# DLRM tower: one fewer one-hot table, merged index load, relocated layer-2 PSUM output, reordered PE and DVE schedule

A Trainium2 kernel in raw Bass, reviewed for correctness before it was run.

## The reference

~~~python
import numpy as np
import jax
import jax.numpy as jnp
def _softmax(x, axis=-1):
    return jax.nn.softmax(x, axis=axis)
def _gelu(x):
    return jax.nn.gelu(x, approximate=True)
def _silu(x):
    return jax.nn.silu(x)
def _sigmoid(x):
    return jax.nn.sigmoid(x)
def _layernorm(x, axis=-1, eps=1e-05):
    m = jnp.mean(x, axis=axis, keepdims=True)
    v = jnp.var(x, axis=axis, keepdims=True)
    return (x - m) / jnp.sqrt(v + eps)
def _scatter_add(tgt, idx, src, axis=0):
    return tgt.at[idx].add(src)
def _segment_sum(src, seg, n):
    return jax.ops.segment_sum(src, seg, n)
kernel_name = 'mk_dlrm_tower_d1_rec_r8_3512b1'
def setup_inputs(seed: int=0):
    np.random.seed(seed)
    _w = jnp.asarray
    def _rec_inputs():
        import jax
        import jax.numpy as jnp
        _tk = jax.random.key(seed)
        ids = jnp.stack([jax.random.randint(jax.random.fold_in(_tk, 200 + f), (512,), 0, v, jnp.int32) for f, v in enumerate([125000, 1250, 1000, 12500, 12500, 1250, 1000, 1000, 1000, 1250, 1000, 1000, 1250, 1250, 1000, 1250, 12500, 12500, 1000, 1000, 12500, 1250, 1250, 1000, 1250, 1000])], axis=1)
        tbl_0 = 0.05 * jax.random.normal(jax.random.fold_in(_tk, 500 + 0), (125000, 128), jnp.float32)
        tbl_1 = 0.05 * jax.random.normal(jax.random.fold_in(_tk, 500 + 1), (1250, 128), jnp.float32)
        tbl_2 = 0.05 * jax.random.normal(jax.random.fold_in(_tk, 500 + 2), (1000, 128), jnp.float32)
        tbl_3 = 0.05 * jax.random.normal(jax.random.fold_in(_tk, 500 + 3), (12500, 128), jnp.float32)
        tbl_4 = 0.05 * jax.random.normal(jax.random.fold_in(_tk, 500 + 4), (12500, 128), jnp.float32)
        tbl_5 = 0.05 * jax.random.normal(jax.random.fold_in(_tk, 500 + 5), (1250, 128), jnp.float32)
        tbl_6 = 0.05 * jax.random.normal(jax.random.fold_in(_tk, 500 + 6), (1000, 128), jnp.float32)
        tbl_7 = 0.05 * jax.random.normal(jax.random.fold_in(_tk, 500 + 7), (1000, 128), jnp.float32)
        tbl_8 = 0.05 * jax.random.normal(jax.random.fold_in(_tk, 500 + 8), (1000, 128), jnp.float32)
        tbl_9 = 0.05 * jax.random.normal(jax.random.fold_in(_tk, 500 + 9), (1250, 128), jnp.float32)
        tbl_10 = 0.05 * jax.random.normal(jax.random.fold_in(_tk, 500 + 10), (1000, 128), jnp.float32)
        tbl_11 = 0.05 * jax.random.normal(jax.random.fold_in(_tk, 500 + 11), (1000, 128), jnp.float32)
        tbl_12 = 0.05 * jax.random.normal(jax.random.fold_in(_tk, 500 + 12), (1250, 128), jnp.float32)
        tbl_13 = 0.05 * jax.random.normal(jax.random.fold_in(_tk, 500 + 13), (1250, 128), jnp.float32)
        tbl_14 = 0.05 * jax.random.normal(jax.random.fold_in(_tk, 500 + 14), (1000, 128), jnp.float32)
        tbl_15 = 0.05 * jax.random.normal(jax.random.fold_in(_tk, 500 + 15), (1250, 128), jnp.float32)
        tbl_16 = 0.05 * jax.random.normal(jax.random.fold_in(_tk, 500 + 16), (12500, 128), jnp.float32)
        tbl_17 = 0.05 * jax.random.normal(jax.random.fold_in(_tk, 500 + 17), (12500, 128), jnp.float32)
        tbl_18 = 0.05 * jax.random.normal(jax.random.fold_in(_tk, 500 + 18), (1000, 128), jnp.float32)
        tbl_19 = 0.05 * jax.random.normal(jax.random.fold_in(_tk, 500 + 19), (1000, 128), jnp.float32)
        tbl_20 = 0.05 * jax.random.normal(jax.random.fold_in(_tk, 500 + 20), (12500, 128), jnp.float32)
        tbl_21 = 0.05 * jax.random.normal(jax.random.fold_in(_tk, 500 + 21), (1250, 128), jnp.float32)
        tbl_22 = 0.05 * jax.random.normal(jax.random.fold_in(_tk, 500 + 22), (1250, 128), jnp.float32)
        tbl_23 = 0.05 * jax.random.normal(jax.random.fold_in(_tk, 500 + 23), (1000, 128), jnp.float32)
        tbl_24 = 0.05 * jax.random.normal(jax.random.fold_in(_tk, 500 + 24), (1250, 128), jnp.float32)
        tbl_25 = 0.05 * jax.random.normal(jax.random.fold_in(_tk, 500 + 25), (1000, 128), jnp.float32)
        _rk = jax.random.fold_in(_tk, 7)
        r_dense_features = -0.000292821 + 1.00034 * jax.random.normal(jax.random.fold_in(_rk, 101), (512, 128), jnp.float32)
        W_top1 = 0.0405887 * jax.random.normal(jax.random.fold_in(_tk, 801), (607, 512), jnp.float32)
        W_top2 = 0.0441942 * jax.random.normal(jax.random.fold_in(_tk, 802), (512, 256), jnp.float32)
        W_top3 = 0.0625 * jax.random.normal(jax.random.fold_in(_tk, 803), (256, 1), jnp.float32)
        b_top1 = jnp.zeros((512,), jnp.float32)
        b_top2 = jnp.zeros((256,), jnp.float32)
        return (r_dense_features, ids, tbl_0, tbl_1, tbl_2, tbl_3, tbl_4, tbl_5, tbl_6, tbl_7, tbl_8, tbl_9, tbl_10, tbl_11, tbl_12, tbl_13, tbl_14, tbl_15, tbl_16, tbl_17, tbl_18, tbl_19, tbl_20, tbl_21, tbl_22, tbl_23, tbl_24, tbl_25, W_top1, b_top1, W_top2, b_top2, W_top3)
    r_dense_features, ids, tbl_0, tbl_1, tbl_2, tbl_3, tbl_4, tbl_5, tbl_6, tbl_7, tbl_8, tbl_9, tbl_10, tbl_11, tbl_12, tbl_13, tbl_14, tbl_15, tbl_16, tbl_17, tbl_18, tbl_19, tbl_20, tbl_21, tbl_22, tbl_23, tbl_24, tbl_25, W_top1, b_top1, W_top2, b_top2, W_top3 = _rec_inputs()
    def _L0_rec_setup():
        import jax, jax.numpy as jnp
        import numpy as np
        F = 26
        _TRIU_I, _TRIU_J = np.triu_indices(F + 1, k=1)
        key = jax.random.key(seed)
        k1, k2 = jax.random.split(key)
        B, D = (4096, 128)
        dense_features = jax.random.normal(k1, (B, D), dtype=jnp.float32)
        sparse_features = jax.random.normal(k2, (B, F, D), dtype=jnp.float32)
        return {'dense_features': dense_features, 'sparse_features': sparse_features}
    _L0_rec_all = _L0_rec_setup()
    _L0_rec_in = {k: v for k, v in _L0_rec_all.items() if k in ()}
    del _L0_rec_all
    return {'r_dense_features': r_dense_features, 'ids': ids, 'tbl_0': tbl_0, 'tbl_1': tbl_1, 'tbl_2': tbl_2, 'tbl_3': tbl_3, 'tbl_4': tbl_4, 'tbl_5': tbl_5, 'tbl_6': tbl_6, 'tbl_7': tbl_7, 'tbl_8': tbl_8, 'tbl_9': tbl_9, 'tbl_10': tbl_10, 'tbl_11': tbl_11, 'tbl_12': tbl_12, 'tbl_13': tbl_13, 'tbl_14': tbl_14, 'tbl_15': tbl_15, 'tbl_16': tbl_16, 'tbl_17': tbl_17, 'tbl_18': tbl_18, 'tbl_19': tbl_19, 'tbl_20': tbl_20, 'tbl_21': tbl_21, 'tbl_22': tbl_22, 'tbl_23': tbl_23, 'tbl_24': tbl_24, 'tbl_25': tbl_25, 'W_top1': W_top1, 'b_top1': b_top1, 'W_top2': W_top2, 'b_top2': b_top2, 'W_top3': W_top3}
def reference(r_dense_features, ids, tbl_0, tbl_1, tbl_2, tbl_3, tbl_4, tbl_5, tbl_6, tbl_7, tbl_8, tbl_9, tbl_10, tbl_11, tbl_12, tbl_13, tbl_14, tbl_15, tbl_16, tbl_17, tbl_18, tbl_19, tbl_20, tbl_21, tbl_22, tbl_23, tbl_24, tbl_25, W_top1, b_top1, W_top2, b_top2, W_top3):
    import jax
    import jax.numpy as jnp
    def _L0_rec_ref(dense_features, sparse_features):
        import jax, jax.numpy as jnp
        import numpy as np
        F = 26
        _TRIU_I, _TRIU_J = np.triu_indices(F + 1, k=1)
        combined = jnp.concatenate([dense_features[:, None, :], sparse_features], axis=1)
        interactions = jnp.einsum('bfd,bgd->bfg', combined, combined)
        interactions_flat = interactions[:, _TRIU_I, _TRIU_J]
        return jnp.concatenate([dense_features, interactions_flat], axis=1)
    e = jnp.stack([tbl_0[ids[:, 0]], tbl_1[ids[:, 1]], tbl_2[ids[:, 2]], tbl_3[ids[:, 3]], tbl_4[ids[:, 4]], tbl_5[ids[:, 5]], tbl_6[ids[:, 6]], tbl_7[ids[:, 7]], tbl_8[ids[:, 8]], tbl_9[ids[:, 9]], tbl_10[ids[:, 10]], tbl_11[ids[:, 11]], tbl_12[ids[:, 12]], tbl_13[ids[:, 13]], tbl_14[ids[:, 14]], tbl_15[ids[:, 15]], tbl_16[ids[:, 16]], tbl_17[ids[:, 17]], tbl_18[ids[:, 18]], tbl_19[ids[:, 19]], tbl_20[ids[:, 20]], tbl_21[ids[:, 21]], tbl_22[ids[:, 22]], tbl_23[ids[:, 23]], tbl_24[ids[:, 24]], tbl_25[ids[:, 25]]], axis=1)
    z = _L0_rec_ref(r_dense_features, e)
    z = z.reshape(z.shape[0], -1)
    h = jnp.concatenate([z, r_dense_features], axis=1)
    h = jnp.maximum(h @ W_top1 + b_top1, 0.0)
    h = jnp.maximum(h @ W_top2 + b_top2, 0.0)
    y = h @ W_top3
    return y
_drawn_inputs = setup_inputs
def setup_inputs(seed=0):
    import zlib
    import numpy as np
    out = dict(_drawn_inputs(seed))
    spreads = {'b_top1': (0.0, 0.1), 'b_top2': (0.0, 0.1)}
    factors = {}
    for name, (base, spread) in spreads.items():
        noise = np.random.default_rng([zlib.crc32(name.encode()), seed]).standard_normal(out[name].shape)
        drawn = base * np.exp(spread * noise) if base else spread * noise
        out[name] = jnp.asarray(drawn.astype(out[name].dtype))
    for name, factor in factors.items():
        out[name] = (out[name] * factor).astype(out[name].dtype)
    return out
~~~

## The kernel before

This version passed the check below.

~~~python
from contextlib import ExitStack
import concourse.bass as bass
from concourse import mybir
F32 = mybir.dt.float32
F32R = mybir.dt.float32r
I32 = mybir.dt.int32
ALU = mybir.AluOpType
ACT = mybir.ActivationFunctionType
P = 128
D = 128
BATCH = 512
BLOCKS = BATCH // P
TABLES = 26
SLOTS = TABLES + 1
PAD = 32
Q = 4
LOW = 3
CHUNKS = (SLOTS - LOW) // Q
assert CHUNKS * Q == SLOTS - LOW and SLOTS + LOW - 1 <= PAD
GCOLS = SLOTS
HID1, HID2 = 512, 256
NC1 = HID1 // P
SELECTED = (2, 6, 7, 8, 10, 11, 14)
GATHERED = tuple(t for t in range(TABLES) if t not in SELECTED)
SEL = len(SELECTED)
EARLY = SEL + 1
SEL_ROWS = 1024
KSEL = SEL_ROWS // P
K_DVE = KSEL - 1
NG = len(GATHERED)
QUARTERS = 4
QS = P // QUARTERS
PER_TILE = QS // Q
TILES = QUARTERS
PER_DMA = P // QS
REST = NG % PER_DMA
def gather_plan():
    whole = NG - REST
    plan = []
    for quarter in range(QUARTERS):
        s = quarter * QS
        gathers = []
        if quarter == 0 and REST % 2:
            gathers.append((NG - 1, 1, s, P))
        if quarter % 2 == 0 and REST >= 2:
            gathers.append((whole, 2, s, 2 * QS))
        gathers += [(t, PER_DMA, s, QS) for t in range(0, whole, PER_DMA)]
        first = (len(gathers) + 1) // 2
        plan += [gathers[:first], gathers[first:]]
    return plan
def merged(gathers):
    out = []
    for m, (t, n, s, ns) in enumerate(gathers):
        if out and out[-1][3:] == (n, s, ns) and out[-1][2] + n * out[-1][1] == t:
            out[-1] = (out[-1][0], out[-1][1] + 1, *out[-1][2:])
        else:
            out.append((m, 1, t, n, s, ns))
    return out
PLAN = gather_plan()
NGRP = len(PLAN)
assert NGRP == 2 * QUARTERS and max(map(len, PLAN)) <= 4
HALF_GRPS = QUARTERS
GATHERS = sum(len(group) for group in PLAN)
FIRST_GATHER = [sum(len(group) for group in PLAN[:i]) for i in range(NGRP)]
def build(nc, ids_d, base_d, sel_ids_d, row_id_d, ident_d, dense_t_d, sel_tbl_d, tables_d,
          w1_pairs_d, w1_dense_d, b1_d, w2_d, b2_d, w3_d, y_d):
    ctx = ExitStack()
    with ctx:
        def sb(name, shape, dt=F32):
            return ctx.enter_context(nc.sbuf_tensor(name, shape, dt))
        def ps(name, shape):
            return ctx.enter_context(nc.psum_tensor(name, shape, F32))
        def sem(name):
            return ctx.enter_context(nc.semaphore(name))
        ids = sb("ids", [P, BLOCKS * GATHERS], I32)
        base = sb("base", [P, BLOCKS * GATHERS], I32)
        idx = sb("idx", [P, BLOCKS * GATHERS], I32)
        sel_ids = sb("sel_ids", [P, SEL, BATCH], I32)
        row_id = sb("row_id", [P, KSEL])
        ident = sb("ident", [P, P])
        sel_tbl = [sb(f"sel_tbl{i}", [P, KSEL, D]) for i in range(SEL)]
        tbl_hi = [sb(f"tbl_hi{i}", [P, KSEL, D], F32R) for i in range(2)]
        tbl_lo = [sb(f"tbl_lo{i}", [P, KSEL, D], F32R) for i in range(2)]
        onehot = [sb(f"onehot{i}", [P, KSEL, BATCH], F32R) for i in range(2)]
        early = sb("early", [P, EARLY, BATCH])
        rows = sb("rows", [P, GATHERS, D])
        feat_t = sb("feat_t", [P, P, PAD])
        pairs = sb("pairs", [P, CHUNKS, P])
        w1_pairs = sb("w1_pairs", [P, CHUNKS, HID1])
        w1_dense2 = sb("w1_dense2", [P, 2, HID1])
        w1_dense = sb("w1_dense", [P, HID1])
        b1 = sb("b1", [P, NC1])
        w2 = sb("w2", [P, NC1, HID2])
        b2 = sb("b2", [P, HID2])
        w3 = sb("w3", [P, HID2])
        hid1_t = sb("hid1_t", [P, NC1, P])
        hid2 = sb("hid2", [P, HID2])
        hid2_w3 = sb("hid2_w3", [P, HID2])
        distance = sb("distance", [P, BATCH])
        y = sb("y", [P, BLOCKS])
        ps_tr = [ps(f"ps_tr{i}", [P, 4, P]) for i in range(2)]
        ps_gram = [ps(f"ps_gram{i}", [P, 2, 512]) for i in range(2)]
        ps_l1 = [ps(f"ps_l1{i}", [P, 2, 256]) for i in range(2)]
        ps_sel = [ps_gram[i // 2][:, i % 2, :] for i in range(4)]
        ps_l2 = ps_gram[0][:, 0, 0:HID2]
        ids_in = sem("ids_in")
        idx_ready = sem("idx_ready")
        row_id_in = sem("row_id_in")
        sel_ids_in = [sem(f"sel_ids_in{i}") for i in range(2)]
        sel_tbl_in = [sem(f"sel_tbl_in{i}") for i in range(SEL)]
        ident_in = sem("ident_in")
        dense_in = sem("dense_in")
        w1_dense_in = sem("w1_dense_in")
        w1_in = sem("w1_in")
        w2_in = sem("w2_in")
        b1_in = sem("b1_in")
        w3_in = sem("w3_in")
        rows_in = [sem(f"rows_in{i}") for i in range(NGRP)]
        low_slots = sem("low_slots")
        pairs_zero = sem("pairs_zero")
        below_dve = sem("below_dve")
        below_act = sem("below_act")
        hid2_biased = sem("hid2_biased")
        distance_done = sem("distance_done")
        w1_dense_sum = sem("w1_dense_sum")
        hi_done = sem("hi_done")
        lo_done = sem("lo_done")
        onehot_dve = sem("onehot_dve")
        onehot_act = sem("onehot_act")
        sel_done = sem("sel_done")
        early_psum = sem("early_psum")
        early_feat = sem("early_feat")
        tr_done = sem("tr_done")
        feat_dve = sem("feat_dve")
        feat_act = sem("feat_act")
        gram_done = sem("gram_done")
        pairs_dve = sem("pairs_dve")
        pairs_act = sem("pairs_act")
        l1_done = sem("l1_done")
        hid1_act = sem("hid1_act")
        hid1_dve = sem("hid1_dve")
        l2_done = sem("l2_done")
        y_done = sem("y_done")
        out_done = sem("out_done")
        block = ctx.enter_context(nc.Block())
        def pairs_out(engine, copy, tile, quads, below, below_count):
            src = ps_gram[tile % 2][:, :, 0:PER_TILE // 2 * Q * GCOLS].rearrange(
                "p h (n j g) -> p h n j g", n=PER_TILE // 2, j=Q)
            own = src[:, :, :, :, LOW:SLOTS].rearrange("p h n j (k q) -> p h n j k q", q=Q)
            dst = pairs[:, :, tile * QS:(tile + 1) * QS].rearrange("p k (h n j) -> p h n j k", h=2, j=Q)
            for j in quads:
                last = copy(dst[96:128, :, :, j, CHUNKS - 2:CHUNKS], src[32 * j:32 * j + 32, :, :, j, 0:2])
            last.then_inc(below, 1)
            for q in range(Q):
                if q == Q - 1:
                    engine.wait_ge(below, below_count)
                for j in quads:
                    last = copy(dst[32 * q:32 * q + SLOTS, :, :, j, :],
                                own[32 * j:32 * j + SLOTS, :, :, j, :, q])
            return last
        @block.sync
        def _(sp):
            sp.dma_start(ids[:], ids_d).then_inc(ids_in, 16)
            sp.dma_start(base[:], base_d).then_inc(ids_in, 16)
            sp.dma_start(sel_ids[:, 0, :], sel_ids_d[0, :].partition_broadcast(P)).then_inc(sel_ids_in[0], 16)
            sp.dma_start(row_id[:], row_id_d).then_inc(row_id_in, 16)
            sp.dma_start(sel_tbl[0][:], sel_tbl_d[0]).then_inc(sel_tbl_in[0], 16)
            sp.dma_start(sel_ids[:, 1:SEL, :].rearrange("p t b -> p (t b)"),
                         sel_ids_d[1:SEL, :].rearrange("t b -> (t b)").partition_broadcast(P)
                         ).then_inc(sel_ids_in[1], 16)
            for i in range(1, SEL):
                sp.dma_start(sel_tbl[i][:], sel_tbl_d[i]).then_inc(sel_tbl_in[i], 16)
            sp.dma_start(early[:, 0, :], dense_t_d).then_inc(dense_in, 16)
            sp.dma_start(ident[:], ident_d).then_inc(ident_in, 16)
            sp.dma_start(w1_dense2[:], w1_dense_d).then_inc(w1_dense_in, 16)
            sp.dma_start(w1_pairs[:], w1_pairs_d).then_inc(w1_in, 16)
            sp.dma_start(b1[:], b1_d).then_inc(b1_in, 16)
            sp.dma_start(w2[:], w2_d).then_inc(w2_in, 16)
            sp.dma_start(b2[:], b2_d.partition_broadcast(P)).then_inc(w3_in, 16)
            sp.dma_start(w3[:], w3_d.partition_broadcast(P)).then_inc(w3_in, 16)
            sp.wait_ge(y_done, BLOCKS)
            sp.dma_start(y_d, y[:]).then_inc(out_done, 16)
            sp.wait_ge(out_done, 16)
        def feat_out(copy, i):
            for m, count, t0, n, s0, ns in merged(PLAN[i]):
                g = EARLY + t0
                last = copy(feat_t[:, s0:s0 + ns, g:g + n * count].rearrange("d s f -> d f s"),
                            ps_tr[i % 2][:, m:m + count, :].rearrange("d m (f s) -> d (m f) s", f=n))
            return last
        @block.gpsimd
        def _(pool):
            pool.wait_ge(ids_in, 32)
            nc.gpsimd.tensor_tensor(idx[:], ids[:], base[:], ALU.add).then_inc(idx_ready, 1)
            pool.wait_ge(idx_ready, 1)
            for c in range(BLOCKS):
                for i, gathers in enumerate(PLAN):
                    if c >= 1:
                        pool.wait_ge(tr_done, (c - 1) * NGRP + i + 1)
                    for n in range(FIRST_GATHER[i], FIRST_GATHER[i] + len(gathers)):
                        col = c * GATHERS + n
                        pool.indirect_dma_start(
                            out=rows[:, n, :], out_offset=None, in_=tables_d,
                            in_offset=bass.IndirectOffsetOnAxis(ap=idx[:, col:col + 1], axis=0),
                        ).then_inc(rows_in[i], 16)
        @block.tensor
        def _(pe):
            def transposes(c, quarter):
                for i in (2 * quarter, 2 * quarter + 1):
                    pe.wait_ge(rows_in[i], (c + 1) * (16 * len(PLAN[i])))
                    if i % 2 == 0:
                        pe.wait_ge(feat_dve, c * HALF_GRPS + (1 + quarter))
                    elif quarter >= 1:
                        pe.wait_ge(feat_act, c * HALF_GRPS + quarter)
                    for m in range(len(PLAN[i])):
                        last = nc.tensor.transpose(ps_tr[i % 2][:, m, :], rows[:, FIRST_GATHER[i] + m, :], ident[:])
                    last.then_inc(tr_done, 1)
            def gram(c, tile):
                pe.wait_ge(feat_dve, c * HALF_GRPS + (tile + 2))
                pe.wait_ge(feat_act, c * HALF_GRPS + (tile + 1))
                if tile == 0:
                    pe.wait_ge(early_feat, c + 1)
                if tile >= 2:
                    pe.wait_ge(pairs_dve, c * TILES + (tile - 1))
                    pe.wait_ge(pairs_act, c * TILES + (tile - 1))
                for n in range(PER_TILE):
                    s = tile * QS + n * Q
                    half, m = divmod(n, PER_TILE // 2)
                    last = nc.tensor.matmul(
                        ps_gram[tile % 2][:, half, m * Q * GCOLS:(m + 1) * Q * GCOLS],
                        feat_t[:, s:s + Q, :].rearrange("d s f -> d (s f)"),
                        feat_t[:, s:s + Q, 0:GCOLS], start=True, stop=True)
                last.then_inc(gram_done, 1)
            def hidden1_dense(c):
                for h in range(NC1):
                    nc.tensor.matmul(ps_l1[h // 2][:, h % 2, 0:P], w1_dense[:, h * P:(h + 1) * P],
                                     early[:, 0, bass.ts(c, P)], start=(h % 2 == 0), stop=False,
                                     skip_group_check=True)
            def hidden1_pairs(c):
                pe.wait_ge(pairs_dve, (c + 1) * TILES)
                pe.wait_ge(pairs_act, (c + 1) * TILES)
                for h in range(NC1):
                    for k in range(CHUNKS):
                        last = nc.tensor.matmul(ps_l1[h // 2][:, h % 2, 0:P], w1_pairs[:, k, h * P:(h + 1) * P],
                                                pairs[:, k, :], start=False, stop=(k == CHUNKS - 1),
                                                skip_group_check=True)
                    if h % 2 == 1:
                        last.then_inc(l1_done, 1)
            def hidden2(c):
                for h in range(NC1):
                    if h == 0:
                        pe.wait_ge(hid1_act, c + 1)
                    if h == 2:
                        pe.wait_ge(hid1_dve, c + 1)
                    last = nc.tensor.matmul(ps_l2, hid1_t[:, h, :], w2[:, h, :], start=(h == 0), stop=(h == NC1 - 1))
                last.then_inc(l2_done, 1)
            for i in range(SEL):
                pe.wait_ge(hi_done, i + 1)
                if i >= 4:
                    pe.wait_ge(sel_done, i - 3)
                for k in range(KSEL):
                    if k < K_DVE:
                        pe.wait_ge(onehot_dve, i * K_DVE + k + 1)
                    else:
                        pe.wait_ge(onehot_act, i * (KSEL - K_DVE) + k - K_DVE + 1)
                    nc.tensor.matmul(ps_sel[i % 4], tbl_hi[i % 2][:, k, :], onehot[i % 2][:, k, :],
                                     start=(k == 0), stop=False)
                pe.wait_ge(lo_done, i + 1)
                for k in range(KSEL):
                    last = nc.tensor.matmul(ps_sel[i % 4], tbl_lo[i % 2][:, k, :], onehot[i % 2][:, k, :],
                                            start=False, stop=(k == KSEL - 1))
                last.then_inc(early_psum, 1)
            pe.wait_ge(ident_in, 16)
            pe.wait_ge(dense_in, 16)
            pe.wait_ge(w1_dense_sum, 1)
            pe.wait_ge(w1_in, 16)
            pe.wait_ge(w2_in, 16)
            def second_half(c):
                transposes(c, 2)
                gram(c, 1)
                gram(c, 2)
                transposes(c, 3)
                hidden1_dense(c)
                gram(c, 3)
            transposes(0, 0)
            transposes(0, 1)
            gram(0, 0)
            with pe.Fori(0, BLOCKS - 1) as c:
                second_half(c)
                transposes(c + 1, 0)
                hidden1_pairs(c)
                transposes(c + 1, 1)
                hidden2(c)
                pe.wait_ge(y_done, c + 1)
                gram(c + 1, 0)
            second_half(BLOCKS - 1)
            hidden1_pairs(BLOCKS - 1)
            hidden2(BLOCKS - 1)
        @block.scalar
        def _(act):
            for i in range(SEL):
                act.wait_ge(sel_tbl_in[i], 16)
                if i >= 2:
                    act.wait_ge(early_psum, i - 1)
                nc.scalar.copy(tbl_hi[i % 2][:], sel_tbl[i][:]).then_inc(hi_done, 1)
                act.wait_ge(row_id_in, 16)
                act.wait_ge(sel_ids_in[min(i, 1)], 16)
                for k in range(K_DVE, KSEL):
                    n = i * (KSEL - K_DVE) + k - K_DVE
                    if n >= 1:
                        act.wait_ge(onehot_act, n)
                    nc.scalar.activation(distance[:], sel_ids[:, i, :], ACT.Abs, bias=row_id[:, k:k + 1],
                                         scale=-1.0).then_inc(distance_done, 1)
                    act.wait_ge(distance_done, n + 1)
                    nc.scalar.activation(onehot[i % 2][:, k, :], distance[:], ACT.Relu, bias=1.0,
                                         scale=-1.0).then_inc(onehot_act, 1)
                if i >= 1:
                    act.wait_ge(early_psum, i)
                    nc.scalar.copy(early[:, i, :], ps_sel[(i - 1) % 4]).then_inc(sel_done, 1)
            act.wait_ge(early_psum, SEL)
            nc.scalar.copy(early[:, SEL, :], ps_sel[(SEL - 1) % 4]).then_inc(sel_done, 1)
            act.wait_ge(sel_done, SEL)
            act.wait_ge(dense_in, 16)
            act.wait_ge(b1_in, 16)
            def early_slots(c):
                nc.scalar.copy(feat_t[:, :, SLOTS:SLOTS + LOW - 1].rearrange("d s f -> d f s"),
                               early[:, 1:LOW, bass.ts(c, P)])
                nc.scalar.copy(feat_t[:, :, 0:EARLY].rearrange("d s f -> d f s"),
                               early[:, :, bass.ts(c, P)]).then_inc(early_feat, 1)
            def gathered_slots(c, quarter):
                for i in (2 * quarter, 2 * quarter + 1):
                    if i % 2 == 1:
                        act.wait_ge(tr_done, c * NGRP + (i + 1))
                        feat_out(nc.scalar.copy, i).then_inc(feat_act, 1)
            def interactions(c, tile):
                act.wait_ge(gram_done, c * TILES + (tile + 1))
                pairs_out(act, nc.scalar.copy, tile, (0, 1), below_act, c * TILES + (tile + 1)).then_inc(pairs_act, 1)
            def second_half(c):
                gathered_slots(c, 2)
                interactions(c, 1)
                gathered_slots(c, 3)
                interactions(c, 2)
                interactions(c, 3)
            def hidden1(c):
                act.wait_ge(l1_done, c * 2 + 1)
                for h in range(2):
                    last = nc.scalar.activation(hid1_t[:, h, :], ps_l1[0][:, h, 0:P], ACT.Relu, bias=b1[:, h:h + 1])
                last.then_inc(hid1_act, 1)
            act.wait_ge(pairs_zero, 1)
            act.wait_ge(feat_dve, 1)
            early_slots(0)
            gathered_slots(0, 0)
            gathered_slots(0, 1)
            interactions(0, 0)
            with act.Fori(0, BLOCKS - 1) as c:
                second_half(c)
                early_slots(c + 1)
                gathered_slots(c + 1, 0)
                hidden1(c)
                gathered_slots(c + 1, 1)
                interactions(c + 1, 0)
            second_half(BLOCKS - 1)
            hidden1(BLOCKS - 1)
        @block.vector
        def _(dve):
            dve.wait_ge(row_id_in, 16)
            for i in range(SEL):
                dve.wait_ge(sel_ids_in[min(i, 1)], 16)
                if i >= 2:
                    dve.wait_ge(early_psum, i - 1)
                for k in range(K_DVE):
                    nc.vector.tensor_scalar(onehot[i % 2][:, k, :], sel_ids[:, i, :], row_id[:, k:k + 1],
                                            None, ALU.is_equal).then_inc(onehot_dve, 1)
                dve.wait_ge(hi_done, i + 1)
                nc.vector.tensor_tensor(tbl_lo[i % 2][:], sel_tbl[i][:], tbl_hi[i % 2][:].bitcast(F32),
                                        ALU.subtract).then_inc(lo_done, 1)
            nc.vector.memset(feat_t[:, :, SLOTS + LOW - 1:PAD], 0.0).then_inc(feat_dve, 1)
            nc.vector.memset(pairs[:], 0.0).then_inc(pairs_zero, 1)
            dve.wait_ge(pairs_zero, 1)
            dve.wait_ge(w1_dense_in, 16)
            nc.vector.tensor_tensor(w1_dense[:], w1_dense2[:, 0, :], w1_dense2[:, 1, :],
                                    ALU.add).then_inc(w1_dense_sum, 1)
            dve.wait_ge(b1_in, 16)
            dve.wait_ge(w3_in, 32)
            def gathered_slots(c, quarter):
                for i in (2 * quarter, 2 * quarter + 1):
                    if i % 2 == 0:
                        dve.wait_ge(tr_done, c * NGRP + (i + 1))
                        feat_out(nc.vector.tensor_copy, i).then_inc(feat_dve, 1)
            def interactions(c, tile):
                dve.wait_ge(gram_done, c * TILES + (tile + 1))
                pairs_out(dve, nc.vector.tensor_copy, tile, (2, 3), below_dve, c * TILES + (tile + 1)).then_inc(pairs_dve, 1)
            def second_half(c):
                gathered_slots(c, 2)
                interactions(c, 1)
                gathered_slots(c, 3)
                interactions(c, 2)
                interactions(c, 3)
            def hidden1(c):
                dve.wait_ge(l1_done, c * 2 + 2)
                for h in range(2, 4):
                    last = nc.vector.tensor_scalar(hid1_t[:, h, :], ps_l1[1][:, h % 2, 0:P], b1[:, h:h + 1], 0.0,
                                                   ALU.add, ALU.max)
                last.then_inc(hid1_dve, 1)
            def output(c):
                dve.wait_ge(l2_done, c + 1)
                nc.vector.tensor_tensor(hid2[:], ps_l2, b2[:], ALU.add).then_inc(hid2_biased, 1)
                dve.wait_ge(hid2_biased, c + 1)
                nc.vector.scalar_tensor_tensor(out=hid2_w3[:], in0=hid2[:], scalar=0.0, in1=w3[:], op0=ALU.max,
                                               op1=ALU.mult, accum_out=y[:, bass.ts(c, 1)]).then_inc(y_done, 1)
            gathered_slots(0, 0)
            gathered_slots(0, 1)
            interactions(0, 0)
            with dve.Fori(0, BLOCKS - 1) as c:
                second_half(c)
                gathered_slots(c + 1, 0)
                hidden1(c)
                gathered_slots(c + 1, 1)
                output(c)
                interactions(c + 1, 0)
            second_half(BLOCKS - 1)
            hidden1(BLOCKS - 1)
            output(BLOCKS - 1)
def kernel(**inputs):
    import numpy as np
    import concourse.bacc as bacc
    from concourse.bass_utils import run_bass_kernel_spmd
    nc = bacc.Bacc("TRN2", target_bir_lowering=False, num_devices=1)
    arrays = {}
    def give(name, a):
        name = "in_" + name
        arrays[name] = np.ascontiguousarray(a)
        return nc.dram_tensor(name, arrays[name].shape, mybir.dt.from_np(arrays[name].dtype),
                              kind="ExternalInput").ap()
    ids = np.asarray(inputs["ids"])
    dense = np.asarray(inputs["r_dense_features"])
    w1 = np.asarray(inputs["W_top1"])
    slot_feature = [0] + [1 + t for t in SELECTED] + [1 + t for t in GATHERED]
    tri_i, tri_j = np.triu_indices(SLOTS, k=1)
    pair_row = {(int(i), int(j)): D + n for n, (i, j) in enumerate(zip(tri_i, tri_j))}
    w1_pairs = np.zeros((P, CHUNKS, HID1), w1.dtype)
    places = {(f, g): (PAD * ((g - LOW) % Q) + f, (g - LOW) // Q) for g in range(LOW, SLOTS) for f in range(g)}
    for f in range(LOW - 1):
        for g in range(f + 1, LOW):
            places[f, g] = (PAD * (Q - 1) + SLOTS + g - 1, CHUNKS - 2 + f)
    for (f, g), (row, chunk) in places.items():
        i, j = sorted((slot_feature[f], slot_feature[g]))
        w1_pairs[row, chunk] = w1[pair_row[i, j]]
    sel_tbl = np.zeros((SEL, SEL_ROWS, D), np.float32)
    for n, t in enumerate(SELECTED):
        sel_tbl[n, :inputs[f"tbl_{t}"].shape[0]] = np.asarray(inputs[f"tbl_{t}"])
    tbl_rows = [inputs[f"tbl_{t}"].shape[0] for t in GATHERED]
    first_row = np.concatenate([[0], np.cumsum(tbl_rows)[:-1]]).astype(np.int32)
    ids_cols, base_cols = [], []
    for c in range(BLOCKS):
        for gathers in PLAN:
            for t0, n, s0, ns in gathers:
                samples = slice(c * P + s0, c * P + s0 + ns)
                ids_cols.append(np.concatenate([ids[samples, GATHERED[t]] for t in range(t0, t0 + n)]))
                base_cols.append(np.repeat(first_row[t0:t0 + n], ns))
    args = [
        give("ids", np.stack(ids_cols, axis=1)),
        give("base", np.stack(base_cols, axis=1)),
        give("sel_ids", ids[:, list(SELECTED)].T),
        give("row_id", np.arange(SEL_ROWS, dtype=np.float32).reshape(P, KSEL)),
        give("ident", np.eye(P, dtype=np.float32)),
        give("dense_t", dense.T),
        give("sel_tbl", sel_tbl.reshape(SEL, P, KSEL, D)),
        give("tables", np.concatenate([np.asarray(inputs[f"tbl_{t}"]) for t in GATHERED])),
        give("w1_pairs", w1_pairs),
        give("w1_dense", np.stack([w1[:D], w1[-D:]], axis=1)),
        give("b1", np.asarray(inputs["b_top1"]).reshape(NC1, P).T),
        give("w2", np.asarray(inputs["W_top2"]).reshape(NC1, P, HID2).transpose(1, 0, 2)),
        give("b2", np.asarray(inputs["b_top2"])),
        give("w3", np.asarray(inputs["W_top3"]).reshape(HID2)),
    ]
    y = nc.dram_tensor("out_y", (P, BLOCKS), F32, kind="ExternalOutput").ap()
    build(nc, *args, y)
    result = run_bass_kernel_spmd(nc, [arrays], core_ids=[0])
    return np.asarray(result.results[0]["out_y"]).T.reshape(BATCH, 1)
~~~

## The change

The change moves table 14 from the one-hot path to the indirect gathers, so the 20 gathered tables divide evenly into five gathers per quarter. It loads ids, bases and row numbers in one DMA and derives `row_id` with a converting copy. It places `ps_l2` in `ps_gram[1]`, so that `gram(c + 1, 0)` need not wait for the output step. It also starts the first transposes during the last one-hot table, splits transposes by group and reorders the PE loop to keep the tensor engine busy.

~~~diff
--- before.py
+++ after.py
@@ -19,9 +19,9 @@
 assert CHUNKS * Q == SLOTS - LOW and SLOTS + LOW - 1 <= PAD
 GCOLS = SLOTS
 HID1, HID2 = 512, 256
 NC1 = HID1 // P
-SELECTED = (2, 6, 7, 8, 10, 11, 14)
+SELECTED = (2, 6, 7, 8, 10, 11)
 GATHERED = tuple(t for t in range(TABLES) if t not in SELECTED)
 SEL = len(SELECTED)
 EARLY = SEL + 1
 SEL_ROWS = 1024
@@ -61,9 +61,9 @@
 assert NGRP == 2 * QUARTERS and max(map(len, PLAN)) <= 4
 HALF_GRPS = QUARTERS
 GATHERS = sum(len(group) for group in PLAN)
 FIRST_GATHER = [sum(len(group) for group in PLAN[:i]) for i in range(NGRP)]
-def build(nc, ids_d, base_d, sel_ids_d, row_id_d, ident_d, dense_t_d, sel_tbl_d, tables_d,
+def build(nc, numbers_d, sel_ids_d, ident_d, dense_t_d, sel_tbl_d, tables_d,
           w1_pairs_d, w1_dense_d, b1_d, w2_d, b2_d, w3_d, y_d):
     ctx = ExitStack()
     with ctx:
         def sb(name, shape, dt=F32):
@@ -71,10 +71,12 @@
         def ps(name, shape):
             return ctx.enter_context(nc.psum_tensor(name, shape, F32))
         def sem(name):
             return ctx.enter_context(nc.semaphore(name))
-        ids = sb("ids", [P, BLOCKS * GATHERS], I32)
-        base = sb("base", [P, BLOCKS * GATHERS], I32)
+        numbers = sb("numbers", [P, 2 * BLOCKS * GATHERS + KSEL], I32)
+        ids = numbers[:, 0:BLOCKS * GATHERS]
+        base = numbers[:, BLOCKS * GATHERS:2 * BLOCKS * GATHERS]
+        row_number = numbers[:, 2 * BLOCKS * GATHERS:]
         idx = sb("idx", [P, BLOCKS * GATHERS], I32)
         sel_ids = sb("sel_ids", [P, SEL, BATCH], I32)
         row_id = sb("row_id", [P, KSEL])
         ident = sb("ident", [P, P])
@@ -101,12 +103,12 @@
         ps_tr = [ps(f"ps_tr{i}", [P, 4, P]) for i in range(2)]
         ps_gram = [ps(f"ps_gram{i}", [P, 2, 512]) for i in range(2)]
         ps_l1 = [ps(f"ps_l1{i}", [P, 2, 256]) for i in range(2)]
         ps_sel = [ps_gram[i // 2][:, i % 2, :] for i in range(4)]
-        ps_l2 = ps_gram[0][:, 0, 0:HID2]
-        ids_in = sem("ids_in")
+        ps_l2 = ps_gram[1][:, 0, 0:HID2]
+        numbers_in = sem("numbers_in")
         idx_ready = sem("idx_ready")
-        row_id_in = sem("row_id_in")
+        row_id_set = sem("row_id_set")
         sel_ids_in = [sem(f"sel_ids_in{i}") for i in range(2)]
         sel_tbl_in = [sem(f"sel_tbl_in{i}") for i in range(SEL)]
         ident_in = sem("ident_in")
         dense_in = sem("dense_in")
@@ -159,12 +161,10 @@
                                 own[32 * j:32 * j + SLOTS, :, :, j, :, q])
             return last
         @block.sync
         def _(sp):
-            sp.dma_start(ids[:], ids_d).then_inc(ids_in, 16)
-            sp.dma_start(base[:], base_d).then_inc(ids_in, 16)
+            sp.dma_start(numbers[:], numbers_d).then_inc(numbers_in, 16)
             sp.dma_start(sel_ids[:, 0, :], sel_ids_d[0, :].partition_broadcast(P)).then_inc(sel_ids_in[0], 16)
-            sp.dma_start(row_id[:], row_id_d).then_inc(row_id_in, 16)
             sp.dma_start(sel_tbl[0][:], sel_tbl_d[0]).then_inc(sel_tbl_in[0], 16)
             sp.dma_start(sel_ids[:, 1:SEL, :].rearrange("p t b -> p (t b)"),
                          sel_ids_d[1:SEL, :].rearrange("t b -> (t b)").partition_broadcast(P)
                          ).then_inc(sel_ids_in[1], 16)
@@ -188,10 +188,10 @@
                             ps_tr[i % 2][:, m:m + count, :].rearrange("d m (f s) -> d (m f) s", f=n))
             return last
         @block.gpsimd
         def _(pool):
-            pool.wait_ge(ids_in, 32)
-            nc.gpsimd.tensor_tensor(idx[:], ids[:], base[:], ALU.add).then_inc(idx_ready, 1)
+            pool.wait_ge(numbers_in, 16)
+            nc.gpsimd.tensor_tensor(idx[:], ids, base, ALU.add).then_inc(idx_ready, 1)
             pool.wait_ge(idx_ready, 1)
             for c in range(BLOCKS):
                 for i, gathers in enumerate(PLAN):
                     if c >= 1:
@@ -203,18 +203,21 @@
                             in_offset=bass.IndirectOffsetOnAxis(ap=idx[:, col:col + 1], axis=0),
                         ).then_inc(rows_in[i], 16)
         @block.tensor
         def _(pe):
-            def transposes(c, quarter):
-                for i in (2 * quarter, 2 * quarter + 1):
-                    pe.wait_ge(rows_in[i], (c + 1) * (16 * len(PLAN[i])))
-                    if i % 2 == 0:
-                        pe.wait_ge(feat_dve, c * HALF_GRPS + (1 + quarter))
-                    elif quarter >= 1:
-                        pe.wait_ge(feat_act, c * HALF_GRPS + quarter)
-                    for m in range(len(PLAN[i])):
-                        last = nc.tensor.transpose(ps_tr[i % 2][:, m, :], rows[:, FIRST_GATHER[i] + m, :], ident[:])
-                    last.then_inc(tr_done, 1)
+            def transposes(c, i):
+                quarter = i // 2
+                pe.wait_ge(rows_in[i], (c + 1) * (16 * len(PLAN[i])))
+                if i % 2 == 0:
+                    pe.wait_ge(feat_dve, c * HALF_GRPS + (1 + quarter))
+                elif quarter >= 1:
+                    pe.wait_ge(feat_act, c * HALF_GRPS + quarter)
+                for m in range(len(PLAN[i])):
+                    last = nc.tensor.transpose(ps_tr[i % 2][:, m, :], rows[:, FIRST_GATHER[i] + m, :], ident[:])
+                last.then_inc(tr_done, 1)
+            def quarter_transposes(c, quarter):
+                transposes(c, 2 * quarter)
+                transposes(c, 2 * quarter + 1)
             def gram(c, tile):
                 pe.wait_ge(feat_dve, c * HALF_GRPS + (tile + 2))
                 pe.wait_ge(feat_act, c * HALF_GRPS + (tile + 1))
                 if tile == 0:
@@ -253,8 +256,11 @@
                         pe.wait_ge(hid1_dve, c + 1)
                     last = nc.tensor.matmul(ps_l2, hid1_t[:, h, :], w2[:, h, :], start=(h == 0), stop=(h == NC1 - 1))
                 last.then_inc(l2_done, 1)
             for i in range(SEL):
+                if i == SEL - 1:
+                    pe.wait_ge(ident_in, 16)
+                    transposes(0, 0)
                 pe.wait_ge(hi_done, i + 1)
                 if i >= 4:
                     pe.wait_ge(sel_done, i - 3)
                 for k in range(KSEL):
@@ -268,42 +274,45 @@
                 for k in range(KSEL):
                     last = nc.tensor.matmul(ps_sel[i % 4], tbl_lo[i % 2][:, k, :], onehot[i % 2][:, k, :],
                                             start=False, stop=(k == KSEL - 1))
                 last.then_inc(early_psum, 1)
-            pe.wait_ge(ident_in, 16)
             pe.wait_ge(dense_in, 16)
             pe.wait_ge(w1_dense_sum, 1)
             pe.wait_ge(w1_in, 16)
             pe.wait_ge(w2_in, 16)
-            def second_half(c):
-                transposes(c, 2)
-                gram(c, 1)
-                gram(c, 2)
-                transposes(c, 3)
-                hidden1_dense(c)
-                gram(c, 3)
-            transposes(0, 0)
             transposes(0, 1)
+            quarter_transposes(0, 1)
             gram(0, 0)
             with pe.Fori(0, BLOCKS - 1) as c:
-                second_half(c)
-                transposes(c + 1, 0)
+                quarter_transposes(c, 2)
+                gram(c, 1)
+                quarter_transposes(c, 3)
+                gram(c, 2)
+                gram(c, 3)
+                hidden1_dense(c)
+                quarter_transposes(c + 1, 0)
                 hidden1_pairs(c)
-                transposes(c + 1, 1)
+                quarter_transposes(c + 1, 1)
                 hidden2(c)
-                pe.wait_ge(y_done, c + 1)
                 gram(c + 1, 0)
-            second_half(BLOCKS - 1)
-            hidden1_pairs(BLOCKS - 1)
-            hidden2(BLOCKS - 1)
+            c = BLOCKS - 1
+            quarter_transposes(c, 2)
+            gram(c, 1)
+            gram(c, 2)
+            transposes(c, 6)
+            hidden1_dense(c)
+            transposes(c, 7)
+            gram(c, 3)
+            hidden1_pairs(c)
+            hidden2(c)
         @block.scalar
         def _(act):
             for i in range(SEL):
                 act.wait_ge(sel_tbl_in[i], 16)
                 if i >= 2:
                     act.wait_ge(early_psum, i - 1)
                 nc.scalar.copy(tbl_hi[i % 2][:], sel_tbl[i][:]).then_inc(hi_done, 1)
-                act.wait_ge(row_id_in, 16)
+                act.wait_ge(row_id_set, 1)
                 act.wait_ge(sel_ids_in[min(i, 1)], 16)
                 for k in range(K_DVE, KSEL):
                     n = i * (KSEL - K_DVE) + k - K_DVE
                     if n >= 1:
@@ -361,9 +370,11 @@
             second_half(BLOCKS - 1)
             hidden1(BLOCKS - 1)
         @block.vector
         def _(dve):
-            dve.wait_ge(row_id_in, 16)
+            dve.wait_ge(numbers_in, 16)
+            nc.vector.tensor_copy(row_id[:], row_number).then_inc(row_id_set, 1)
+            dve.wait_ge(row_id_set, 1)
             for i in range(SEL):
                 dve.wait_ge(sel_ids_in[min(i, 1)], 16)
                 if i >= 2:
                     dve.wait_ge(early_psum, i - 1)
@@ -413,10 +424,10 @@
             with dve.Fori(0, BLOCKS - 1) as c:
                 second_half(c)
                 gathered_slots(c + 1, 0)
                 hidden1(c)
+                output(c)
                 gathered_slots(c + 1, 1)
-                output(c)
                 interactions(c + 1, 0)
             second_half(BLOCKS - 1)
             hidden1(BLOCKS - 1)
             output(BLOCKS - 1)
@@ -456,13 +467,12 @@
             for t0, n, s0, ns in gathers:
                 samples = slice(c * P + s0, c * P + s0 + ns)
                 ids_cols.append(np.concatenate([ids[samples, GATHERED[t]] for t in range(t0, t0 + n)]))
                 base_cols.append(np.repeat(first_row[t0:t0 + n], ns))
+    row_number = np.arange(SEL_ROWS, dtype=np.int32).reshape(P, KSEL)
     args = [
-        give("ids", np.stack(ids_cols, axis=1)),
-        give("base", np.stack(base_cols, axis=1)),
+        give("numbers", np.concatenate([np.stack(ids_cols, axis=1), np.stack(base_cols, axis=1), row_number], axis=1)),
         give("sel_ids", ids[:, list(SELECTED)].T),
-        give("row_id", np.arange(SEL_ROWS, dtype=np.float32).reshape(P, KSEL)),
         give("ident", np.eye(P, dtype=np.float32)),
         give("dense_t", dense.T),
         give("sel_tbl", sel_tbl.reshape(SEL, P, KSEL, D)),
         give("tables", np.concatenate([np.asarray(inputs[f"tbl_{t}"]) for t in GATHERED])),
~~~

## The check

The check is the build for the chip, then a run in the instruction-level simulator with its race detector on. The run must end, and the outputs must be finite and agree with the reference within bounds. The ways it can end:

A. it passes
B. a data race: two accesses to the same memory (SBUF, PSUM or DRAM) that nothing orders, a PSUM bank conflict among them
C. a semaphore race: a wait that different increments can meet, or an increment or clear that is not ordered with a wait and can change what the wait sees
D. deadlock or hang: instructions wait on each other for ever, whether the build finds the cycle, the simulator stops, or the run times out
E. NaN or inf turns up in an output or on the way
F. wrong values: finite, but they differ from the reference by more than the check allows
G. a read of memory that was never written or still holds another tile's data, or an access out of bounds
H. the build refuses the kernel: no space, an operand or instruction that the hardware rules do not allow, or a check of the builder such as low-precision accumulation
I. the chip stops the program with an error

## The review, before the run

**Plan and shapes.** `SEL`=6, `EARLY`=7, `NG`=20, `REST`=0.
- Each quarter has five gathers, split 3 and 2. `GATHERS`=20 and `FIRST_GATHER`=0,3,5,8,10,13,15,18.
- Gathered slots run 7..26, early slots 0..6, duplicates 27..28, and the memset covers 29..31. Every `feat_t` column is written.
- `merged` collapses each group to one copy. At most three transposes go into the four slots of `ps_tr`.
- SBUF use falls and PSUM stays at 8 banks.

**`numbers`.** The tile has 160+8 int32 columns, all loaded by one DMA. Pool and DVE both wait `numbers_in` 16. `row_id` is an int32-to-fp32 copy of values below 1024, so it is exact. DVE waits on its own `row_id_set` before the pointer-scalar read, and ACT waits on it too. All three host parts are int32.

**`transposes(0, 0)` inside the one-hot loop.** PE at i=5 waits `feat_dve >= 1`, which DVE raises only after its whole table loop.
- DVE at i=5 needs `early_psum >= 4` and `hi_done >= 6`.
- ACT at i=5 needs `early_psum >= 4` for that copy.
- PE has already issued tables 0..4, so there is no cycle. `ps_tr[0]` is otherwise unused then.

**`ps_l2` in `ps_gram[1]`, with `pe.wait_ge(y_done, c + 1)` removed.** This deserves the least trust.
- Before the write: `hidden1_pairs(c)` waits both pair semaphores to 4(c+1), so tile 3 has left `ps_gram[1]`.
- During the read: `gram(c + 1, 0)` and ACT's `interactions(c + 1, 0)` use only `ps_gram[0]`, so the banks differ.
- Next overwrite: `gram(c+1, 1)` waits `feat_dve >= 4(c+1)+3`. With the memset's 1, that requires `gathered_slots(c + 1, 1)`. `output(c)` now precedes that call on DVE, and its `hid2_biased` wait completes the PSUM read. The moved line is what makes this safe.

**`hid2` and `hid2_w3` across trips.** `y_done` no longer feeds PE. The order survives: `output(c)`, then a later DVE `feat_dve` increment, then PE `gram(c+1,1)`, then `gram_done`, then DVE `interactions(c+1,1)`, then `output(c+1)`.

**`ps_tr` reuse.**
- Even groups wait `feat_dve` 4c+1+quarter, which is the previous even group's copy.
- Odd groups wait `feat_act` 4c+quarter.
- Group 1 has no wait, but `gram(c, 3)` precedes it on PE and waits `feat_act >= 4c+4`, which covers group 7.
- `tr_done` is still raised in group order 0..7 in prologue, loop and tail.

**Loop progress.**
- Group 6 needs `feat_dve` 4c+4. DVE supplies it after `interactions(c,0)`, whose gram is already issued.
- `gram(c,3)` needs quarter 3 copied, which follows `interactions(c,1)`. `gram(c,1)` was issued before the quarter-3 transposes.
- `output(c)` on DVE waits `l2_done`. Before `hidden2(c)`, PE needs `feat_dve` only to 4c+6, which `gathered_slots(c+1,0)` supplies earlier, plus ACT's group 1.
- The tail has the same dependencies and no cycle.

**Other reuse.**
- `feat_t` for c+1 is written after `tr_done` or `gram_done` values that follow `gram(c,3)`.
- `pairs` is rewritten after `gram(c+1,0)`, which follows `hidden1_pairs(c)`.
- `ps_l1` is restarted by `hidden1_dense` after `hidden2(c-1)` waited `hid1_act` and `hid1_dve`. Its start flag falls only on the first matmul in each bank, which suits the bank-wide bit clear in the Trainium skill's "PSUM — Partial Sum Buffer".
- `rows` is refilled only after the matching `tr_done`. Each `rows_in` wait is for the full sum (48 or 32 per block).
- `ps_sel` reuse at i=4,5 waits `sel_done` 1,2. ACT waits for all six before `early_feat`.

**Numerics.** Table 14 is now gathered in exact fp32. The `w1_pairs` placement follows `slot_feature`, which is rebuilt from the new tuples.

Chances: A 92%, B 3%, C 1%, D 1%, E 0.5%, F 1%, G 0.5%, H 1%, I 0%.
Forecast: A

## The result

The version passed the check.

## Why

The version passed. That result fixes the outcome; the orderings below are read from the code, and none of the broken variants was run.

**Layer-2 output in `ps_gram[1]`.** PE writes `ps_l2` in `hidden2(c)`.
- Before that, `hidden1_pairs(c)` runs `pe.wait_ge(pairs_dve, (c + 1) * TILES)` and the same wait on `pairs_act`. Both readers have therefore finished tile 3, the last user of `ps_gram[1]`.
- While DVE reads `ps_l2`, `gram(c + 1, 0)` writes `ps_gram[0]`, and of the two `ps_gram` tensors ACT reads only `ps_gram[0]`. That is why `gram(c + 1, 0)` no longer needs `pe.wait_ge(y_done, c + 1)`.
- The next writer of the bank is `gram(c + 1, 1)`. It waits `feat_dve` at 4(c+1)+3. The memset gives 1 and earlier blocks give 4(c+1), so the last two counts come from `gathered_slots(c + 1, 0)` and `gathered_slots(c + 1, 1)`.
- On DVE, `output(c)` now stands between those two calls, and its `dve.wait_ge(hid2_biased, c + 1)` completes the PSUM read first.

Two slips lie close by.
- With `output(c)` left after `gathered_slots(c + 1, 1)`, the count could be reached before the read. `gram` at tile 1 has no `pairs` wait, so nothing would order the two accesses.
- With `output(c)` moved ahead of `gathered_slots(c + 1, 0)`, the kernel would deadlock. On DVE, `output(c)` would stand first and `gathered_slots(c + 1, 0)` behind it. On PE, `transposes(c + 1, 2)` stands before `hidden2(c)`. DVE would wait for `l2_done` from `hidden2(c)`, while PE waited for `feat_dve` 4c+6 from the call behind `output(c)`.

**`transposes(0, 0)` inside the one-hot loop.** PE waits for `feat_dve` 1 there, which DVE raises only after its last table.
- At i=5, DVE needs `early_psum` 4 and `hi_done` 6. ACT's copy for table 5 also needs `early_psum` 4.
- PE has issued tables 0 to 4 by then, which gives 5.
- Inserted before table 4, the transposes would still have 4 completions behind them. Before table 3 there would be only 3, and DVE and PE would wait for each other.

**`ps_tr` reuse.**
- Even groups wait on `feat_dve` for the previous even copy, and odd groups from quarter 1 on wait on `feat_act`.
- Group 1 has no `feat_act` wait of its own. `gram(c, 3)` stands before it on PE and waits `feat_act` at 4c+4, which includes group 7's copy.

**New PE order.**
- In the loop, though not in the tail, `gram(c, 2)` now follows the quarter-3 transposes. These need `feat_dve` 4c+4 and `feat_act` 4c+3, the quarter-2 copies.
- DVE and ACT make those copies before `interactions(c, 1)`. `gram(c, 3)` needs the quarter-3 copies, which follow `interactions(c, 1)`, and `gram(c, 1)` is already issued.

**Index data.**
- `numbers` has 2·80+8 = 168 int32 columns and one completion of 16, which Pool and DVE both await.
- `row_id` holds integers below 1024, so the cast is exact. `row_id_set` orders the cast before DVE's and ACT's scalar reads.
- With 20 gathered tables, `REST` is 0, each quarter has 3+2 gathers, and host columns and device columns follow the same `PLAN`.

**What stays open.** The pass does not show which wait was the tight one in time, nor by how much the values agreed with the reference. `hid2` is reused across blocks with no direct wait on `y_done` in DVE. Its order rests on later DVE increments that pass through PE and back, and the race detector raised nothing there.

## On a chip

No chip run is shown. The Trainium skill's "PSUM — Partial Sum Buffer" says that two engines in one bank and quadrant at once raise a collision error, and that the colliding accesses mostly read wrong data or lose their writes; the code keeps `ps_l2` clear of that by semaphore order, which does not depend on simulator timing. How precisely the chip computes the float32r one-hot products is open, and nothing shown settles it.

## The review in hindsight

The forecast was right. The step that decided it was naming the relocated `ps_l2` as the place of least trust and counting `feat_dve` to 4(c+1)+3. That tied the removed `y_done` wait to the moved `output(c)` line: "The moved line is what makes this safe." The review checked that order for a cycle too, finding that PE needs `feat_dve` only to 4c+6 before `hidden2(c)`.

It also counted `early_psum` at the early transposes and found the indirect cover for group 1 through `gram(c, 3)`.

## What to carry to other kernels

When a wait is removed because a buffer moved to another bank, find the next writer of the new bank and count which increment it waits for; then check that the reader stands before that increment on its own engine and that its read has completed by then. Check also the earlier users of the new bank and whatever else the removed wait ordered. Check the same move in the other direction as well: a call placed too early can wait on work that is queued behind its own engine's next signal. When work is hoisted into an earlier loop, count how many completions that loop has issued by then against what the other engines still need.
